# Filler matmuls on the tensor engine in the waiting gaps before the attention heads, around the second routing count, and before the routed expert tiles

A Trainium2 kernel in raw Bass, reviewed for correctness before it was run.

## The reference

~~~python
import numpy as np
import jax
import jax.numpy as jnp
def _softmax(x, axis=-1):
    return jax.nn.softmax(x, axis=axis)
def _gelu(x):
    return jax.nn.gelu(x, approximate=True)
def _silu(x):
    return jax.nn.silu(x)
def _sigmoid(x):
    return jax.nn.sigmoid(x)
def _layernorm(x, axis=-1, eps=1e-05):
    m = jnp.mean(x, axis=axis, keepdims=True)
    v = jnp.var(x, axis=axis, keepdims=True)
    return (x - m) / jnp.sqrt(v + eps)
def _scatter_add(tgt, idx, src, axis=0):
    return tgt.at[idx].add(src)
def _segment_sum(src, seg, n):
    return jax.ops.segment_sum(src, seg, n)
kernel_name = 'mk_decoder_preln_d1_seqx_r4_de38f0'
def setup_inputs(seed: int=0):
    np.random.seed(seed)
    _w = jnp.asarray
    def _rec_inputs():
        import jax
        import jax.numpy as jnp
        _rk = jax.random.key(seed)
        x = 7.22e-05 + 1 * jax.random.normal(jax.random.fold_in(_rk, 1), (2, 1024, 256), jnp.float32)
        _lenS = 1024 - jax.random.randint(jax.random.fold_in(_rk, 7), (2,), 0, max(1, 1024 // 4) + 1, jnp.int32)
        _lenS2 = 64 - jax.random.randint(jax.random.fold_in(_rk, 8), (2,), 0, max(1, 64 // 4) + 1, jnp.int32)
        _ctx_768P = jax.random.normal(jax.random.fold_in(_rk, 11), (2, 16, 192), jnp.float32)
        _ctx_768c = jax.random.dirichlet(jax.random.fold_in(_rk, 511), 0.3 * jnp.ones((16,), jnp.float32), (2, 64))
        _ctx_768t = jnp.einsum('bsk,bkd->bsd', _ctx_768c, _ctx_768P)
        _ctx_768t = _ctx_768t * jax.lax.rsqrt(jnp.mean(jnp.square(_ctx_768t)) + 1e-12) * 0.953939
        ctx_768 = 2.09791e-05 + 1.00001 * (_ctx_768t + 0.3 * jax.random.normal(jax.random.fold_in(_rk, 611), (2, 64, 192), jnp.float32))
        return (x, ctx_768)
    x, ctx_768 = _rec_inputs()
    def _L0_attn_setup():
        import jax, jax.numpy as jnp
        import numpy as np
        D_MODEL = 256
        N_HEADS = 16
        HEAD_DIM = D_MODEL // N_HEADS
        D_LATENT = 64
        LAMBDA_DECAY = 0.01
        TIME_STEP = 0.01
        CLAMP = 10000.0
        def _reference_tuple_inner(x, Wq, Wk, Wv, Wo, W_down_kv, W_up_k, W_up_v):
            B, S, _ = x.shape
            q = x @ Wq
            k = x @ Wk
            v = x @ Wv
            latent_kv = (k + v) @ W_down_kv
            k_rec = latent_kv @ W_up_k
            v_rec = latent_kv @ W_up_v
            def heads(t):
                return t.reshape(B, S, N_HEADS, HEAD_DIM).transpose(0, 2, 1, 3)
            qh, kh, vh = (heads(q), heads(k_rec), heads(v_rec))
            scale = 1.0 / (jnp.sqrt(jnp.float32(D_MODEL)) + 1e-08)
            scores = jnp.einsum('bhqd,bhkd->bhqk', qh, kh) * scale
            scores = jnp.clip(jnp.nan_to_num(scores, nan=-1000000000.0), -CLAMP, CLAMP)
            idx = jnp.arange(S, dtype=jnp.float32)
            decay = jnp.exp(-LAMBDA_DECAY * TIME_STEP * jnp.abs(idx[:, None] - idx[None, :]))
            scores = scores * decay[None, None, :, :]
            scores = jnp.clip(jnp.nan_to_num(scores, nan=-1000000000.0), -CLAMP, CLAMP)
            attn = jax.nn.softmax(scores, axis=-1)
            out = jnp.einsum('bhqk,bhkd->bhqd', attn, vh)
            out = out.transpose(0, 2, 1, 3).reshape(B, S, D_MODEL)
            return (out @ Wo, latent_kv)
        key = jax.random.key(seed)
        ks = jax.random.split(key, 8)
        B, S = (2, 512)
        def w(k, i, o):
            return jax.random.normal(k, (i, o), dtype=jnp.float32) * 0.02
        return {'x': jax.random.normal(ks[0], (B, S, D_MODEL), dtype=jnp.float32), 'Wq': w(ks[1], D_MODEL, D_MODEL), 'Wk': w(ks[2], D_MODEL, D_MODEL), 'Wv': w(ks[3], D_MODEL, D_MODEL), 'Wo': w(ks[4], D_MODEL, D_MODEL), 'W_down_kv': w(ks[5], D_MODEL, D_LATENT), 'W_up_k': w(ks[6], D_LATENT, D_MODEL), 'W_up_v': w(ks[7], D_LATENT, D_MODEL)}
    _L0_attn_all = _L0_attn_setup()
    _L0_attn_in = {k: v for k, v in _L0_attn_all.items() if k in ('Wq', 'Wk', 'Wv', 'Wo', 'W_down_kv', 'W_up_k', 'W_up_v')}
    del _L0_attn_all
    def _L0_xattn_setup():
        import jax, jax.numpy as jnp
        import numpy as np
        NUM_HEADS = 16
        key = jax.random.key(seed)
        ks = jax.random.split(key, 8)
        dim, cond_dim = (256, 192)
        B, N, condN = (4, 512, 256)
        s = lambda k, shp, fan: jax.random.normal(k, shp, dtype=jnp.float32) * fan ** (-0.5)
        return {'x': jax.random.normal(ks[0], (B, N, dim), dtype=jnp.float32), 'cond': jax.random.normal(ks[1], (B, condN, cond_dim), dtype=jnp.float32), 'q_w': s(ks[2], (dim, dim), dim), 'q_b': jnp.zeros((dim,), jnp.float32), 'kv_w': s(ks[3], (cond_dim, 2 * dim), cond_dim), 'kv_b': jnp.zeros((2 * dim,), jnp.float32), 'proj_w': s(ks[4], (dim, dim), dim), 'proj_b': jnp.zeros((dim,), jnp.float32)}
    _L0_xattn_all = _L0_xattn_setup()
    _L0_xattn_in = {k: v for k, v in _L0_xattn_all.items() if k in ('q_w', 'q_b', 'kv_w', 'kv_b', 'proj_w', 'proj_b')}
    del _L0_xattn_all
    def _L0_ffn_setup():
        import jax, jax.numpy as jnp
        import numpy as np
        B, S, D = (2, 512, 256)
        E, K, F = (16, 2, 128)
        FS = 256
        key = jax.random.key(seed)
        ks = jax.random.split(key, 8)
        def w(k, shape, fan_in):
            return jax.random.normal(k, shape, jnp.float32) / np.sqrt(fan_in).astype(np.float32)
        return {'x': jax.random.normal(ks[0], (B, S, D), jnp.float32), 'Wr': w(ks[1], (D, E), D), 'Wg': w(ks[2], (E, D, F), D), 'Wu': w(ks[3], (E, D, F), D), 'Wd': w(ks[4], (E, F, D), F), 'Sg': w(ks[5], (D, FS), D), 'Su': w(ks[6], (D, FS), D), 'Sd': w(ks[7], (FS, D), FS)}
    _L0_ffn_all = _L0_ffn_setup()
    _L0_ffn_in = {k: v for k, v in _L0_ffn_all.items() if k in ('Wr', 'Wg', 'Wu', 'Wd', 'Sg', 'Su', 'Sd')}
    del _L0_ffn_all
    return {'x': x, 'ctx_768': ctx_768, 'L0_attn_Wq': _L0_attn_in['Wq'], 'L0_attn_Wk': _L0_attn_in['Wk'], 'L0_attn_Wv': _L0_attn_in['Wv'], 'L0_attn_Wo': _L0_attn_in['Wo'], 'L0_attn_W_down_kv': _L0_attn_in['W_down_kv'], 'L0_attn_W_up_k': _L0_attn_in['W_up_k'], 'L0_attn_W_up_v': _L0_attn_in['W_up_v'], 'L0_xattn_q_w': _L0_xattn_in['q_w'], 'L0_xattn_q_b': _L0_xattn_in['q_b'], 'L0_xattn_kv_w': _L0_xattn_in['kv_w'], 'L0_xattn_kv_b': _L0_xattn_in['kv_b'], 'L0_xattn_proj_w': _L0_xattn_in['proj_w'], 'L0_xattn_proj_b': _L0_xattn_in['proj_b'], 'L0_ffn_Wr': _L0_ffn_in['Wr'], 'L0_ffn_Wg': _L0_ffn_in['Wg'], 'L0_ffn_Wu': _L0_ffn_in['Wu'], 'L0_ffn_Wd': _L0_ffn_in['Wd'], 'L0_ffn_Sg': _L0_ffn_in['Sg'], 'L0_ffn_Su': _L0_ffn_in['Su'], 'L0_ffn_Sd': _L0_ffn_in['Sd']}
def reference(x, ctx_768, L0_attn_Wq, L0_attn_Wk, L0_attn_Wv, L0_attn_Wo, L0_attn_W_down_kv, L0_attn_W_up_k, L0_attn_W_up_v, L0_xattn_q_w, L0_xattn_q_b, L0_xattn_kv_w, L0_xattn_kv_b, L0_xattn_proj_w, L0_xattn_proj_b, L0_ffn_Wr, L0_ffn_Wg, L0_ffn_Wu, L0_ffn_Wd, L0_ffn_Sg, L0_ffn_Su, L0_ffn_Sd):
    import jax
    import jax.numpy as jnp
    def _L0_attn_ref(x, Wq, Wk, Wv, Wo, W_down_kv, W_up_k, W_up_v):
        import jax, jax.numpy as jnp
        import numpy as np
        D_MODEL = 256
        N_HEADS = 16
        HEAD_DIM = D_MODEL // N_HEADS
        D_LATENT = 64
        LAMBDA_DECAY = 0.01
        TIME_STEP = 0.01
        CLAMP = 10000.0
        def _reference_tuple_inner(x, Wq, Wk, Wv, Wo, W_down_kv, W_up_k, W_up_v):
            B, S, _ = x.shape
            q = x @ Wq
            k = x @ Wk
            v = x @ Wv
            latent_kv = (k + v) @ W_down_kv
            k_rec = latent_kv @ W_up_k
            v_rec = latent_kv @ W_up_v
            def heads(t):
                return t.reshape(B, S, N_HEADS, HEAD_DIM).transpose(0, 2, 1, 3)
            qh, kh, vh = (heads(q), heads(k_rec), heads(v_rec))
            scale = 1.0 / (jnp.sqrt(jnp.float32(D_MODEL)) + 1e-08)
            scores = jnp.einsum('bhqd,bhkd->bhqk', qh, kh) * scale
            scores = jnp.clip(jnp.nan_to_num(scores, nan=-1000000000.0), -CLAMP, CLAMP)
            idx = jnp.arange(S, dtype=jnp.float32)
            decay = jnp.exp(-LAMBDA_DECAY * TIME_STEP * jnp.abs(idx[:, None] - idx[None, :]))
            scores = scores * decay[None, None, :, :]
            scores = jnp.clip(jnp.nan_to_num(scores, nan=-1000000000.0), -CLAMP, CLAMP)
            attn = jax.nn.softmax(scores, axis=-1)
            out = jnp.einsum('bhqk,bhkd->bhqd', attn, vh)
            out = out.transpose(0, 2, 1, 3).reshape(B, S, D_MODEL)
            return (out @ Wo, latent_kv)
        return _reference_tuple_inner(x, Wq, Wk, Wv, Wo, W_down_kv, W_up_k, W_up_v)[0]
    def _L0_xattn_ref(x, cond, q_w, q_b, kv_w, kv_b, proj_w, proj_b):
        import jax, jax.numpy as jnp
        import numpy as np
        NUM_HEADS = 16
        B, N, C = x.shape
        condN = cond.shape[1]
        H = NUM_HEADS
        hd = C // H
        scale = hd ** (-0.5)
        q = (x @ q_w + q_b).reshape(B, N, H, hd).transpose(0, 2, 1, 3)
        kv = (cond @ kv_w + kv_b).reshape(B, condN, 2, H, hd)
        k = kv[:, :, 0].transpose(0, 2, 1, 3)
        v = kv[:, :, 1].transpose(0, 2, 1, 3)
        attn = jnp.einsum('bhnd,bhmd->bhnm', q * scale, k)
        attn = jax.nn.softmax(attn, axis=-1)
        out = jnp.einsum('bhnm,bhmd->bhnd', attn, v)
        out = out.transpose(0, 2, 1, 3).reshape(B, N, C)
        return out @ proj_w + proj_b
    def _L0_ffn_ref(x, Wr, Wg, Wu, Wd, Sg, Su, Sd):
        import jax, jax.numpy as jnp
        import numpy as np
        B, S, D = (2, 512, 256)
        E, K, F = (16, 2, 128)
        FS = 256
        b, s, d = x.shape
        T = b * s
        xf = x.reshape(T, d)
        shared = jax.nn.silu(xf @ Sg) * (xf @ Su) @ Sd
        probs = jax.nn.softmax(xf @ Wr, axis=-1)
        topk_p, topk_i = jax.lax.top_k(probs, K)
        n_exp = Wr.shape[1]
        cw = jnp.zeros((T, n_exp), x.dtype).at[jnp.arange(T)[:, None], topk_i].add(topk_p)
        def step(acc, ew):
            wg, wu, wd, c = ew
            y = jax.nn.silu(xf @ wg) * (xf @ wu) @ wd
            return (acc + y * c[:, None], None)
        routed, _ = jax.lax.scan(step, jnp.zeros_like(xf), (Wg, Wu, Wd, cw.T))
        return (routed + shared).reshape(b, s, d)
    x = x + _L0_attn_ref(_layernorm(x, axis=-1), L0_attn_Wq, L0_attn_Wk, L0_attn_Wv, L0_attn_Wo, L0_attn_W_down_kv, L0_attn_W_up_k, L0_attn_W_up_v)
    x = x + _L0_xattn_ref(_layernorm(x, axis=-1), ctx_768, L0_xattn_q_w, L0_xattn_q_b, L0_xattn_kv_w, L0_xattn_kv_b, L0_xattn_proj_w, L0_xattn_proj_b)
    x = x + _L0_ffn_ref(_layernorm(x, axis=-1), L0_ffn_Wr, L0_ffn_Wg, L0_ffn_Wu, L0_ffn_Wd, L0_ffn_Sg, L0_ffn_Su, L0_ffn_Sd)
    return x
_drawn_inputs = setup_inputs
def setup_inputs(seed=0):
    import zlib
    import numpy as np
    out = dict(_drawn_inputs(seed))
    spreads = {'L0_xattn_q_b': (0.0, 0.8), 'L0_xattn_kv_b': (0.0, 0.8), 'L0_xattn_proj_b': (0.0, 0.8)}
    factors = {'L0_attn_Wq': 8.0,
     'L0_attn_Wk': 8.0,
     'L0_attn_Wv': 8.0,
     'L0_attn_Wo': 8.0,
     'L0_attn_W_down_kv': 8.0,
     'L0_attn_W_up_k': 8.0,
     'L0_attn_W_up_v': 8.0,
     'ctx_768': 2.934,
     'L0_xattn_q_w': 6.502,
     'L0_ffn_Wr': 8.0,
     'L0_ffn_Wg': 8.0,
     'L0_ffn_Wu': 7.896,
     'L0_ffn_Wd': 7.943,
     'L0_ffn_Sg': 8.0,
     'L0_ffn_Su': 8.0,
     'L0_ffn_Sd': 8.0}
    for name, (base, spread) in spreads.items():
        noise = np.random.default_rng([zlib.crc32(name.encode()), seed]).standard_normal(out[name].shape)
        drawn = base * np.exp(spread * noise) if base else spread * noise
        out[name] = jnp.asarray(drawn.astype(out[name].dtype))
    for name, factor in factors.items():
        out[name] = (out[name] * factor).astype(out[name].dtype)
    return out
~~~

## The kernel before

This version passed the check below.

Parts that the change does not touch are left out, as marked.

~~~python
from contextlib import ExitStack
import concourse.bass as bass
from concourse import mybir
ALU = mybir.AluOpType
ACT = mybir.ActivationFunctionType
F32 = mybir.dt.float32
BF16 = mybir.dt.bfloat16
I32 = mybir.dt.int32
U32 = mybir.dt.uint32
AX_X = mybir.AxisListType.X
RMAX = bass.bass_isa.ReduceOp.max
ds = bass.ds
P = 128
B, S, D = 2, 1024, 256
T = B * S
TILES = T // P
CT = 4
CHUNK = CT * P
HCHUNK = CHUNK // 2
NCHUNK = T // CHUNK
KD = D // P
H, HD = 16, 16
HH = P // HD
ST = S // P
LAT = 64
CS, CD = 64, 192
E_ROUTED, F = 16, 128
FS = 256
WCOLS = KD * F * 2 + D
TOPK = 2
SLOT_TILES = TOPK * T // P + E_ROUTED - 1
PAIRS = TOPK * TILES
CLAMP = 10000.0
DECAY = 0.01 * 0.01
EPS = 1e-5
ATTN_SCALE = 1.0 / 16.0
X_SCALE = HD ** -0.5
NPART = 3
NPROD = 6
SROWS = NPROD * HD
PRODUCTS = ((0, 0, 0, 1, 1, 2), (0, 1, 2, 0, 1, 0))
NB = 2 * (SROWS // HD)
UNITS = B * KD
NH = 8
HW = T // NH
HT = HW // P
QUADS = 4
SPAN = 72.0
SPAN_LOW = 70.0
SHIFT = 56.0
NSTACK = 3
VAL_MIN, VAL_MAX = 0.1, 1000.0
def decoder_layer(nc, x, ctx_in, wq, wk, wv, wo, w_down, w_up_k, w_up_v, xq_w, xq_b, xkv_w, xkv_b,
                  xproj_w, xproj_b, wr, wg, wu, wd, sg, su, sd, out):
    with ExitStack() as stack:
        def sb(name, shape, dt=F32):
            return stack.enter_context(nc.sbuf_tensor(name, shape, dt))
        def sem(name):
            return stack.enter_context(nc.semaphore(name))
        ps = stack.enter_context(nc.psum_tensor("ps", [P, 8, 512], F32))
# ... lines 61 to 167 left out
        TE = TILES * E_ROUTED
# ... lines 169 to 192 left out
        zeros = wcur[:].rearrange("p a n -> p (a n)")[:, KD * CHUNK:KD * CHUNK + D]
        ones_bf = sb("ones_bf", [P, P], BF16)
        not_before = sb("not_before", [P, P], BF16)
        earlier = obT[:].rearrange("p (a e) -> p a e", e=E_ROUTED)
# ... lines 197 to 222 left out
        x_slots = nc.dram_tensor("x_slots", [SLOT_TILES * P, D], F32, kind="Internal").ap()
        y_tok = nc.dram_tensor("y_tok", [P + TOPK * T + SLOT_TILES * P, D], F32, kind="Internal").ap()
# ... lines 225 to 292 left out
        NW = 6
        LN0 = NCHUNK + 1
        RING = 2
        PIECES = (0, 4, 8, 9, 11, 13, 15, 16)
        NPIECE = len(PIECES) - 1
        NFIRST = 2
        FIRST_TILES = TOPK * T // 2 // P + E_ROUTED - 1
        LOAD_STEP = FIRST_TILES + 4
        COMB_STEP = LOAD_STEP + 3
        OUT_BANK = (0, 2, 6, 6, 6, 6, 6, 6)
        T3_BANK = (6, 6, 6, 7, 7, 5, 5, 4)
        HALF = TILES // 2
# ... lines 305 to 308 left out
        def _(sp):
# ... lines 310 to 327 left out
            with nc.allow_non_contiguous_dma("biases, one channel to a partition"):
                sp.dma_start(xkb_sb[:], xkv_b[0:D].rearrange("(k p) -> p k", p=P)).then_inc(s_ctx_in, 16)
                sp.dma_start(xqb_sb[:], xq_b.rearrange("(k p) -> p k", p=P)).then_inc(s_w, 16)
                sp.dma_start(wr_sb[:], wr.rearrange("(k p) n -> p k n", p=P)).then_inc(s_w, 16)
            sp.dma_start(projb[:], xproj_b.rearrange("(a n) -> a n", a=1).to_broadcast([P, D])).then_inc(s_w, 16)
            sp.dma_start(wo_sb[:], wo.rearrange("(k p) n -> p k n", p=P)).then_inc(s_w, 16)
            sp.dma_start(xq_sb[:], xq_w.rearrange("(k p) n -> p k n", p=P)).then_inc(s_w, 16)
            sp.dma_start(xproj_sb[:], xproj_w.rearrange("(k p) n -> p k n", p=P)).then_inc(s_w, 16)
            sp.wait_ge(s_zero, 1)
            sp.dma_start(x_slots.rearrange("(n p) d -> p n d", p=P), zeros.unsqueeze(1).to_broadcast([P, SLOT_TILES, D]))\
                .then_inc(s_zero, 16)
            def load_head(u, j, ts=(0, 1)):
# ... lines 340 to 400 left out
        def _(pool):
# ... lines 402 to 406 left out
            nc.gpsimd.memset(xv_pair[:], 0.0).then_inc(s_const, 1)
            nc.gpsimd.memset(ones_bf[:], 1.0).then_inc(s_const, 1)
            nc.gpsimd.memset(not_before[:], -1.0).then_inc(s_tri, 1)
            nc.gpsimd.memset(zeros, 0.0).then_inc(s_zero, 1)
# ... lines 411 to 468 left out
            for h in range(NH):
# ... lines 470 to 478 left out
                pool.wait_ge(s_n2, h + 1)
                nc.gpsimd.tensor_tensor(rh, rh, projb[:].unsqueeze(1).to_broadcast([P, HT, D]), ALU.add).then_inc(s_pb, 1)
            for h in range(NH - 2):
                pool.wait_ge(s_ln3, 1 if h < 3 else 2 if h < 4 else 3)
# ... lines 483 to 494 left out
                        n = HALF * (TOPK * g + r) + t % HALF
                        if n > 1:
                            pool.wait_ge(s_scatter[(n - 2) % 4], 16 * ((n - 2) // 4 + 1))
                        nc.gpsimd.indirect_dma_start(x_slots, bass.IndirectOffsetOnAxis(ap=place_i[:, r, t:t + 1], axis=0),
                                                     xe[:, t, :], None).then_inc(s_scatter[n % 4], 16)
            pool.wait_ge(s_dest, 2)
            for j in range(SLOT_TILES):
                pool.wait_ge(s_yt, j + 1)
                nc.gpsimd.indirect_dma_start(y_tok, bass.IndirectOffsetOnAxis(ap=dest_i[:, j:j + 1], axis=0),
                                             yt[j % 4], None).then_inc(s_yst[j % 4], 16)
        @block.tensor
        def _(pe):
            for s in (s_sc, s_pT_ps, s_o_ps):
                pe.sem_inc(s, 1)
            pe.wait_ge(s_const, 6)
            pe.wait_ge(s_pool, 8)
            pe.wait_ge(s_wkv, 1)
            for m in range(KD):
                for k in range(KD):
                    mm = nc.tensor.transpose(ps[:, 4, (m * KD + k) * P:(m * KD + k + 1) * P], wkv_sb[:, k, m * P:(m + 1) * P],
                                             ident[:])
            mm.then_inc(s_wd_ps, 1)
            pe.wait_ge(s_wd, 1)
            pe.wait_ge(s_wkv_in, 48)
            for k in range(KD):
                for m in range(KD):
                    mm = nc.tensor.matmul(ps[:, 5, k * LAT:(k + 1) * LAT], wkvT[:, m, k * P:(k + 1) * P], wdown_sb[:, m, :],
                                          start=(m == 0), stop=(m == KD - 1))
            mm.then_inc(s_wd_ps, 1)
            def chunk_in(c):
                pe.wait_ge(s_xn, c + 1)
                after(pe, s_lat, c)
                after(pe, s_nred, c - 2)
                for k in range(KD):
                    for t in range(CT):
                        mm = nc.tensor.transpose(ps[:, k, t * P:(t + 1) * P], xn[:, t, k * P:(k + 1) * P], ident[:])
                mm.then_inc(s_xnT_ps, 1)
            def latent(c):
                pe.wait_ge(s_xnT, c + 1)
                for k in range(KD):
                    for n in range(2):
                        mm = nc.tensor.matmul(ps[n * LAT:(n + 1) * LAT, 0, 0:HCHUNK], wkvd_sb[:, k, :],
                                              xnT[:, k, n * HCHUNK:(n + 1) * HCHUNK], start=(k == 0), stop=(k == KD - 1),
                                              tile_position=(0, n * LAT))
                mm.then_inc(s_lat_ps, 1)
            def queries(c):
                after(pe, s_q, 2 * c)
                for n in range(KD):
                    for k in range(KD):
                        mm = nc.tensor.matmul(ps[:, 2 + n, :], wq_sb[:, k, n * P:(n + 1) * P], xnT[:, k, :],
                                              start=(k == 0), stop=(k == KD - 1))
                mm.then_inc(s_q_ps, 1)
            def keys_up(c):
                pe.wait_ge(s_lat, c + 1)
                after(pe, s_k, (KD + 1) * c)
                for m in range(KD):
                    for n in range(2):
                        rows = slice(n * LAT, (n + 1) * LAT)
                        mm = nc.tensor.matmul(ps[:, 4 + n, m * HCHUNK:(m + 1) * HCHUNK], wup_sb[rows, 0, m * P:(m + 1) * P],
                                              latT[rows, :], start=True, stop=True, tile_position=(n * LAT, 0))
                mm.then_inc(s_k_ps, 1)
            def values_up(c):
                after(pe, s_v, 2 * c)
                for i in range(CT // 2):
                    for n in range(2):
                        rows = slice(n * LAT, (n + 1) * LAT)
                        mm = nc.tensor.matmul(ps[:, 6 + n, i * D:(i + 1) * D], latT[rows, i * P:(i + 1) * P],
                                              wup_sb[rows, 1, :], start=True, stop=True, tile_position=(n * LAT, 0))
                mm.then_inc(s_v_ps, 1)
            def norms(c):
                pe.wait_ge(s_q, 2 * (c + 1))
                pe.wait_ge(s_k, (KD + 1) * (c + 1))
                pe.wait_ge(s_xnT, min(c + 3, NCHUNK))
                after(pe, s_nred, c)
                for t in range(2):
                    for k in range(KD):
                        r = 2 * HD * (KD * t + k)
                        mm = nc.tensor.matmul(ps[r:r + 2 * HD, 1, :], head_ind_bf[:], squares[:, t, k, c * CHUNK:(c + 1) * CHUNK],
                                              start=True, stop=True, tile_position=(0, r))
                mm.then_inc(s_norm_ps, 1)
            pe.wait_ge(s_wd, 2)
            chunk_in(0)
            pe.wait_ge(s_wq_in, 16 * (1 + 2 * (P // LAT)))
            for c in range(NCHUNK):
                latent(c)
                queries(c)
                if c + 1 < NCHUNK:
                    chunk_in(c + 1)
                keys_up(c)
                values_up(c)
                if c > 0:
                    norms(c - 1)
            pe.wait_ge(s_ctx_in, 16 * 6)
            pe.wait_ge(s_q, 2 * NCHUNK)
            for b in range(B):
                nc.tensor.transpose(ps[:, 2, b * P:(b + 1) * P], ctx_sb[:, b, 0:P], ident[:])
                mm = nc.tensor.transpose(ps[0:CD - P, 3, b * P:(b + 1) * P], ctx_sb[:, b, P:CD], ident[:])
            mm.then_inc(s_cT_ps, 1)
            norms(NCHUNK - 1)
            pe.wait_ge(s_kmean, 1)
            nc.tensor.matmul(ps[0:2 * HD, 4, 0:B * KD], head_ind[:], ksq[:].rearrange("p b k -> p (b k)"),
                             start=True, stop=True).then_inc(s_kmean, 1)
            pe.wait_ge(s_cT, 2)
            pe.wait_ge(s_v, 2 * NCHUNK)
            pe.wait_ge(s_nred, NCHUNK)
            pe.wait_ge(s_flag, 1)
            short = pe.value_load(flag_i[0:1, 0:1], min_val=0, max_val=1)
            def head_scores(m, kt, g3):
                after(pe, s_exp, m - 2)
                first = kt // 4
                for g in (first, 1 - first):
                    nc.tensor.matmul(ps[:, score_bank(g3, kt) + g, :], kstack[g3][:, kt * P:(kt + 1) * P],
                                     qstack[g3][:, 1 - first, 512 * g:512 * (g + 1)], start=True, stop=True).then_inc(s_fs, 1)
            def weighted(n, m, kt, r):
                pe.wait_ge(s_exp, m + 1)
                if kt == 0:
                    pe.wait_ge(s_vcur, n + 1)
                    after(pe, s_ob, n - 1)
                for g in range(4):
                    out_g = ps[2 * HD * g:2 * HD * (g + 1), 6 + r, 0:256].rearrange("p (t q) -> p t q", q=2 * HD)
                    mm = nc.tensor.matmul(out_g, vcur[:, r, kt, :],
                                          pT_ring[kt % 4].rearrange("p (t g q) -> p g t q", g=4, q=2 * HD)[:, g, :, :],
                                          start=(kt == 0), stop=(kt == ST - 1), tile_position=(0, 2 * HD * g))
                mm.then_inc(s_pv, 1)
            def head_steps(n, r, g3, rounds, first=False):
                for kt in range(0, ST, 2):
                    m = ST * n + kt
                    if kt == 0:
                        pe.wait_ge(s_stack[g3], 16 * NB * (rounds + 1))
                    head_scores(m, kt, g3)
                    head_scores(m + 1, kt + 1, g3)
                    for back in (3, 2):
                        if kt >= back:
                            weighted(n, m - back, kt - back, r)
                        elif not first:
                            weighted(n - 1, m - back, ST + kt - back, 1 - r)
            def out_transposes_in(h):
                if h > 2:
                    pe.wait_ge(s_res, h)
                for k in range(KD):
                    for t in range(HT):
                        mm = nc.tensor.transpose(ps[:, OUT_BANK[h], k * HW + t * P:k * HW + (t + 1) * P],
                                                 att[:, HT * h + t, k * P:(k + 1) * P], ident[:])
                mm.then_inc(s_T1, 1)
            def project_out(h):
                pe.wait_ge(s_oT, h + 1)
                for t in range(HT):
                    for k in range(KD):
                        mm = nc.tensor.matmul(ps[:, OUT_BANK[h], t * D:(t + 1) * D],
                                              oT_cur[h % 2][:, k * HW + t * P:k * HW + (t + 1) * P],
                                              wo_sb[:, k, :], start=(k == 0), stop=(k == KD - 1))
                mm.then_inc(s_op, 1)
            def out_begin():
                pe.wait_ge(s_w, 16 * NW)
                out_transposes_in(0)
                out_transposes_in(1)
            def context_keys():
                for n in range(KD):
                    dst = ps[:, 4, n * P:(n + 1) * P].rearrange("p (b s) -> p b s", b=B)
                    nc.tensor.matmul(dst, xkv_hi[:, n * P:(n + 1) * P], ctxT_hi[:, :, 0:CS], start=True, stop=False)
                    mm = nc.tensor.matmul(dst, xkv_lo[:, n * P:(n + 1) * P], ctxT_lo[:, :, 0:CS], start=False, stop=True)
                mm.then_inc(s_ck_ps, 1)
            def context_values(b):
                dst = ps[:, 5, b * D:(b + 1) * D]
                nc.tensor.matmul(dst, ctxT_hi[:, b, :], xkv_hi[:, D:], start=True, stop=False)
                nc.tensor.matmul(dst, ctxT_lo[:, b, :], xkv_lo[:, D:], start=False, stop=False)
                mm = nc.tensor.matmul(dst, ones_row[:], brow[:], start=False, stop=True)
                if b == B - 1:
                    mm.then_inc(s_cv_ps, 1)
            def out_first():
                project_out(0)
                out_transposes_in(2)
                project_out(1)
                context_keys()
                context_values(0)
            with pe.If(short == 1):
                head_steps(0, 0, 0, 0, first=True)
                head_steps(1, 1, 1, 0)
                with pe.Fori(0, (B * H - 2) // 6) as i:
                    for h in range(2, 8):
                        head_steps(6 * i + h, h % 2, h % NSTACK, 2 * i + h // NSTACK)
                n = B * H - 1
                for kt in (ST - 3, ST - 2, ST - 1):
# ... lines 678 to 680 left out
            def scores(half, b, n, qt, odd):
                pe.wait_ge(s_qm, n * ST + qt + 2)
                pe.wait_ge(s_clip, n * ST + qt + 1)
                for g in range(2):
                    mm = nc.tensor.matmul(ps[:, 2 * odd + g, :], qm[:, odd * P:(odd + 1) * P],
                                          kT[:, ds(half, 1), ds(b * S + g * 512, 512)].rearrange("p a n -> p (a n)"),
                                          start=True, stop=True)
                mm.then_inc(s_sc, 1)
            with pe.If(short == 0):
# ... lines 690 to 731 left out
            def cross_scores(h):
# ... lines 733 to 738 left out
                for t in range(HT):
                    for k in range(KD):
                        for i in range(QUADS):
                            mm = nc.tensor.matmul(ps[:, i, (t * KD + k) * P:(t * KD + k + 1) * P],
                                                  xqT[group(i), k, h * HW + t * P:h * HW + (t + 1) * P],
                                                  xk_pair[group(i), b, k, :, :].rearrange("p e s -> p (e s)"),
                                                  start=True, stop=True, tile_position=(2 * HD * i, 0))
                mm.then_inc(s_xs, 1)
            def cross_maxima_in(h):
# ... lines 748 to 751 left out
            def cross_scores_in(h):
                pe.wait_ge(s_mT, h + 1)
                b = h * HT // ST
                for k in range(KD):
                    for i in range(QUADS):
                        nc.tensor.matmul(ps[:, i, k * HW:(k + 1) * HW], xk_pair[group(i), b, k, :, :].rearrange("p e s -> p (e s)"),
                                         xqT[group(i), k, h * HW:(h + 1) * HW], start=True, stop=False,
                                         tile_position=(2 * HD * i, 0))
                    for i in range(QUADS):
                        mm = nc.tensor.matmul(ps[:, i, k * HW:(k + 1) * HW], max_out[group(i), k, :, :].rearrange("p e s -> p (e s)"),
                                              maxT_cur[h % 2][group(i), :], start=False, stop=True,
                                              tile_position=(2 * HD * i, 0))
                mm.then_inc(s_xsT, 1)
            def cross_values(h):
# ... lines 766 to 770 left out
                for k in range(KD):
                    for i in range(QUADS):
                        mm = nc.tensor.matmul(ps[group(i), 5, k * HW:(k + 1) * HW], ones_pair[:], xpT_ring[h % 4][:, i, k, :],
                                              start=True, stop=True, tile_position=(0, 2 * HD * i))
                mm.then_inc(s_xsum, 1)
                after(pe, s_res2, h)
                for k in range(KD):
                    for i in range(QUADS):
                        mm = nc.tensor.matmul(ps[group(i), 4, k * HW:(k + 1) * HW], xv_pair[:, b, QUADS * k + i, :],
                                              xpT_ring[h % 4][:, i, k, :], start=True, stop=True, tile_position=(0, 2 * HD * i))
                mm.then_inc(s_xo, 1)
            def cross_project(h):
# ... lines 783 to 824 left out
            def counts(g):
# ... lines 826 to 829 left out
                for t in range(HALF * (g + 1)):
                    first = max(t - HALF * g, 0)
                    nc.tensor.matmul(ct[:, first:, :], ones_bf[:],
                                     picked[:, t:t + 1, :].to_broadcast([P, HALF + 1 - first, E_ROUTED]),
                                     start=(t == 0), stop=False)
                nc.tensor.matmul(ct[:, 0:HALF, :], not_before[:], picked[:, HALF * g:HALF * (g + 1), :],
                                 start=False, stop=True).then_inc(s_count_ps, 1)
            def gate_up(m, c):
                pe.wait_ge(s_wcur[m], 48)
                pe.wait_ge(s_fT, HT * (c + 1))
                after(pe, s_hid, KD * (c - 1) + m + 1)
                if c == 0:
                    pe.wait_ge(s_xp, NH)
                for a in range(2):
                    for k in range(KD):
                        mm = nc.tensor.matmul(ps[:, 2 * m + a, :], wcur[:, m, (2 * a + k) * F:(2 * a + k + 1) * F],
                                              fT[:, k, c * CHUNK:(c + 1) * CHUNK], start=(k == 0), stop=(k == KD - 1))
                mm.then_inc(s_gu, 1)
            def down(c):
                pe.wait_ge(s_hid, KD * (c + 1))
                if c == 0:
                    pe.wait_ge(s_fT, NH)
                    pe.wait_ge(s_res2, NH)
                after(pe, s_acc, c)
                for t in range(CT):
                    for m in range(KD):
                        mm = nc.tensor.matmul(ps[:, 4 + t // 2, (t % 2) * D:(t % 2 + 1) * D],
                                              hid[c % 2][:, m, t * P:(t + 1) * P], wcur[:, m, 4 * F:],
                                              start=(m == 0), stop=(m == KD - 1))
                mm.then_inc(s_y, 1)
            for h in range(NH + 1):
                if h < NH:
                    cross_in(h)
                if 2 < h + 2 < NH:
                    out_transposes_in(h + 2)
                if 0 <= h - 1 < NH:
                    cross_scores(h - 1)
                if h == NH:
                    router(1)
                if 0 <= h - 2 < NH:
                    cross_values(h - 2)
                if h == NH - 1:
                    expert_in(1)
                if h == NH:
                    router(2)
                if 0 <= h < NH:
                    cross_queries(h)
                if h == 0:
                    context_values(1)
                if 0 <= h - 1 < NH:
                    cross_maxima_in(h - 1)
                if h == NH - 1:
                    expert_in(2)
                if h == NH:
                    router(3)
                if h + 2 < NH:
                    project_out(h + 2)
                if 0 <= h - 1 < NH:
                    cross_scores_in(h - 1)
                if h == NH - 2:
                    expert_in(0)
                if h == NH - 1:
                    expert_in(3)
                    router(0)
                if 0 <= h - 2 < NH:
                    cross_project(h - 2)
            gate_up(0, 0)
            counts(0)
            cross_values(NH - 1)
            expert_in(4)
            gate_up(1, 0)
            cross_project(NH - 1)
            expert_in(5)
            router(4)
            router(5)
            gate_up(0, 1)
            expert_in(6)
            expert_in(7)
            router(6)
            router(7)
            gate_up(1, 1)
            counts(1)
            down(0)
            gate_up(0, 2)
            gate_up(1, 2)
            down(1)
            gate_up(0, 3)
            gate_up(1, 3)
            down(2)
            down(3)
            def destinations():
                for n in range(PAIRS):
                    i = pair_of(n)
                    mm = nc.tensor.matmul(ps[:, 6, dest_cols], row_hot[:, i, :], tile_hot[:, i, :, :].rearrange("p h n -> p (h n)"),
                                          start=(n == 0), stop=(n == PAIRS - 1))
                mm.then_inc(s_dest_ps, 1)
            pe.wait_ge(s_hot, PAIRS + PAIRS // 4)
            destinations()
            def tile_weights(j):
                return pe.value_load(owner_i[0:1, ds(j, 1)], min_val=0, max_val=(E_ROUTED - 1) * WCOLS)
            def tile_transposes(j, r):
                pe.wait_ge(s_xt[r], 16 * (j // 4 + 1))
                after(pe, s_tT, j - 1)
                for k in range(KD):
                    mm = nc.tensor.transpose(ps[:, r % 2, k * P:(k + 1) * P], xt[r][:, k * P:(k + 1) * P], ident[:])
                mm.then_inc(s_tT_ps, 1)
            def tile_gate_up(j, r, w):
                pe.wait_ge(s_tT, j + 1)
                after(pe, s_thid, j - 1)
                for k in range(KD):
                    mm = nc.tensor.matmul(ps[:, 2 + r % 2, 0:2 * F], xtT[r][:, k, :],
                                          wflat[:, ds(w + k * 2 * F, 2 * F)],
                                          start=(k == 0), stop=(k == KD - 1))
                mm.then_inc(s_tgu, 1)
            def tile_hidden_transpose(j, r):
                pe.wait_ge(s_thid, j + 1)
                after(pe, s_hT, j - 1)
                nc.tensor.transpose(ps[:, 4 + r % 2, 0:F], hid_s[r % 2], ident[:]).then_inc(s_hT_ps, 1)
            def tile_down(j, r, w):
                pe.wait_ge(s_hT, j + 1)
                after(pe, s_yt, j - 1)
                if isinstance(j, int) and j == 0:
                    pe.wait_ge(s_dest, 1)
                nc.tensor.matmul(ps[:, 6 + r % 2, 0:D], hT[r % 2],
                                 wflat[:, ds(w + 4 * F, D)], start=True, stop=True)\
                    .then_inc(s_ty_ps, 1)
            def tile_steps(first, n):
                w = {}
                for i in range(n):
                    j, peeled = first + i, isinstance(first, int)
                    if not peeled or j + 1 < SLOT_TILES:
                        w[i + 1] = tile_weights(j + 1)
                        tile_gate_up(j + 1, (i + 1) % 4, w[i + 1])
                    tile_hidden_transpose(j, i % 4)
                    if not peeled or j + 3 < SLOT_TILES:
                        tile_transposes(j + 3, (i + 3) % 4)
                    if not peeled or j > 0:
                        if i - 1 not in w:
                            w[i - 1] = tile_weights(j - 1)
                        tile_down(j - 1, (i - 1) % 4, w[i - 1])
            pe.wait_ge(s_wres, 48 * E_ROUTED)
            for j in range(3):
                tile_transposes(j, j)
            pe.wait_ge(s_owner, 1)
            tile_gate_up(0, 0, tile_weights(0))
            pe.wait_ge(s_acc, NCHUNK)
            tile_steps(0, 4)
            with pe.Fori(0, (SLOT_TILES - 7) // 8) as i:
                tile_steps(8 * i + 4, 8)
            tile_steps(SLOT_TILES - 3, 3)
            tile_down(SLOT_TILES - 1, 2, tile_weights(SLOT_TILES - 1))
        @block.scalar
        def _(act):
            for s in (s_std, s_prob, s_pT):
                act.sem_inc(s, 1)
            def two_banks(first):
                return ps[:, first:first + 2, :]
            def bring_in(function, place):
                nc.scalar.activation(act_scratch[:, place:place + 1], head_ind[:, 0:1], function)
            def root(c):
                act.wait_ge(s_var, c + 2)
                nc.scalar.activation(std[:, c * CT:(c + 1) * CT], std[:, c * CT:(c + 1) * CT], ACT.Sqrt).then_inc(s_std, 1)
            act.wait_ge(s_grow, 2)
            nc.scalar.activation(grow[0], pT[:, 0, :], ACT.Exp, scale=DECAY)
            nc.scalar.activation(grow[1], pT[:, 0, :], ACT.Exp, scale=-DECAY).then_inc(s_grow, 1)
            act.wait_ge(s_pool, 8)
            bring_in(ACT.Sqrt, 0)
            root(0)
            act.wait_ge(s_wd_ps, 1)
            nc.scalar.copy(wkvT.rearrange("p m n -> p (m n)"), ps[:, 4, :]).then_inc(s_wd, 1)
            act.wait_ge(s_wd_ps, 2)
            nc.scalar.copy(wkvd_sb, ps[:, 5, 0:KD * LAT].rearrange("p (k n) -> p k n", k=KD)).then_inc(s_wd, 1)
            def chunk_in(c):
                act.wait_ge(s_xnT_ps, c + 1)
                after(act, s_q_ps, c)
                nc.scalar.copy(xnT[:], two_banks(0)).then_inc(s_xnT, 1)
            def latent(c):
                act.wait_ge(s_lat_ps, c + 1)
                after(act, s_k_ps, c)
# ... lines 1009 to 1245 left out
        def _(dve):
# ... lines 1247 to 1297 left out
            def head_constants():
# ... lines 1299 to 1304 left out
                nc.vector.tensor_scalar(max_out[:].rearrange("p k e s -> p (k e) s"),
                                        row_in_group[:].unsqueeze(2).to_broadcast([P, 4, CS]), -1.0, None, ALU.mult)\
                    .then_inc(s_sel, 1)
            done = [0]
# ... lines 1309 to 1363 left out
            dve.wait_ge(s_reda, 1)
            nc.vector.tensor_tensor(fl[:, 0:2], reda[:, 0:1].to_broadcast([P, 2]), reda[:, 1:4:2], ALU.mult)
            nc.vector.tensor_scalar(fl[:, 2:3], reda[:, 4:5], CT * D * VAL_MIN ** 2, None, ALU.is_ge)
            nc.vector.tensor_scalar(fl[:, 3:4], reda[:, 4:5], VAL_MAX ** 2, None, ALU.is_le)
# ... lines 1368 to 1387 left out
            def normalise(n):
# ... lines 1389 to 1392 left out
                nc.vector.tensor_tensor(att[:, ds(n // H * ST, ST), ds(n % H * HD, HD)], o[:, :, 0:HD],
                                        rinv8[:].unsqueeze(2).to_broadcast([P, ST, HD]), ALU.mult)
            def head_values(n, r):
                after(dve, s_pv, ST * (n - 1))
# ... lines 1397 to 1408 left out
            with dve.If(short == 1):
                head_steps(0, 0, 0, first=True)
                head_steps(1, 1, 1)
                with dve.Fori(0, (B * H - 2) // 6) as i:
# ... lines 1413 to 1528 left out
            def choices(g):
                ts = slice(HALF * g, HALF * (g + 1))
                shape = [P, HALF, E_ROUTED]
                dve.wait_ge(s_lg_ps, NH // 2 * (g + 1))
                nc.vector.tensor_copy(logit[:, ts, :], ps[:, 6 + g, 0:HALF * E_ROUTED].rearrange("p (t e) -> p t e", e=E_ROUTED))
# ... lines 1534 to 1542 left out
                for r in range(TOPK):
                    nc.vector.tensor_tensor(pick[r][:, ts, :], eidx[:].unsqueeze(1).to_broadcast(shape),
                                            topf[:, ts, r:r + 1].to_broadcast(shape), ALU.is_equal)
                nc.vector.drain()
                nc.vector.tensor_tensor(picked[:, ts, :], pick[0][:, ts, :], pick[1][:, ts, :], ALU.add).then_inc(s_picked, 1)
            square = [P, E_ROUTED, E_ROUTED]
            counted = ps[:, 6, count_cols].rearrange("p (g t e) -> p g t e", g=2, e=E_ROUTED)
            def exclusive(tiles, first):
                nc.vector.drain()
                nc.vector.tensor_tensor(over, earlier, tiles.unsqueeze(1).to_broadcast(square), ALU.mult)
                nc.vector.drain()
                nc.vector.tensor_reduce(first, over, AX_X, ALU.add)
                nc.vector.drain()
            def places(g):
                ts = slice(HALF * g, HALF * (g + 1))
                shape = [P, HALF, E_ROUTED]
                ct = counted[:, g, :, :]
                def by_tile(row):
                    return row[:].unsqueeze(1).to_broadcast(shape)
                dve.wait_ge(s_count_ps, g + 1)
                nc.vector.tensor_tensor(over, ct[:, HALF, :].unsqueeze(2).to_broadcast(square),
                                        limit[:].unsqueeze(1).to_broadcast(square), ALU.is_gt)
                if g == 1:
                    nc.vector.tensor_tensor(mine[:, ts, :], ct[:, 0:HALF, :], by_tile(room), ALU.is_ge)
# ... lines 1567 to 1605 left out
            def hot(n):
                i = pair_of(n)
                t, r = i % TILES, i // TILES
                nc.vector.scalar_tensor_tensor(out=tile_hot[:, i, :, :], in0=jidx[:].unsqueeze(1).to_broadcast([P, 2, SLOT_TILES]),
                                               scalar=part_f[:, 1, r, t:t + 1],
                                               in1=high_low[:, i, :].unsqueeze(2).to_broadcast([P, 2, SLOT_TILES]),
                                               op0=ALU.is_equal, op1=ALU.mult).then_inc(s_hot, 1)
            def hots(first, last):
                for n in range(first, last):
                    hot(n)
            def ended_by(g, number):
                nc.vector.tensor_tensor(ended, jidx[:].unsqueeze(2).to_broadcast([P, SLOT_TILES, E_ROUTED]),
                                        stop[:, g, :].unsqueeze(1).to_broadcast([P, SLOT_TILES, E_ROUTED]), ALU.is_ge)
                nc.vector.drain()
                nc.vector.tensor_reduce(number, ended, AX_X, ALU.add)
# ... lines 1621 to 1631 left out
            def tables():
# ... lines 1633 to 1638 left out
                nc.vector.tensor_copy(high_low[:, :, 0], count_i[:, P:P + PAIRS])
                nc.vector.tensor_copy(high_low[:, :, 1], count_i[:, P + PAIRS:].to_broadcast([P, PAIRS]))
                nc.vector.tensor_scalar(limit[:], eidx[:], float(P), None, ALU.mult)
                square = [P, E_ROUTED, E_ROUTED]
                nc.vector.tensor_tensor(earlier, eidx[:].unsqueeze(2).to_broadcast(square),
                                        eidx[:].unsqueeze(1).to_broadcast(square), ALU.is_gt)
            dve.wait_ge(s_ones, 5)
            for h in range(-4, NH):
# ... lines 1647 to 1687 left out
            hidden(1, 0)
            nc.vector.tensor_tensor(wtop[:], top[:, :, 0:TOPK], top[:, :, 0:1].to_broadcast([P, TILES, TOPK]), ALU.subtract)
            nc.vector.tensor_tensor(below, logit, top[:, :, 0:1].to_broadcast([P, TILES, E_ROUTED]), ALU.subtract)\
                .then_inc(s_soft, 1)
            places(1)
# ... lines 1693 to 1729 left out
            nc.vector.drain()
            nc.vector.tensor_tensor(wtop[:], wtop[:], reinv[:].unsqueeze(2).to_broadcast([P, TILES, TOPK]), ALU.mult)\
                .then_inc(s_wtop, 1)
            dve.wait_ge(s_wtop, 1)
# ... lines 1734 to 1775 left out
_INS = ["x", "ctx_768", "L0_attn_Wq", "L0_attn_Wk", "L0_attn_Wv", "L0_attn_Wo", "L0_attn_W_down_kv", "L0_attn_W_up_k",
        "L0_attn_W_up_v", "L0_xattn_q_w", "L0_xattn_q_b", "L0_xattn_kv_w", "L0_xattn_kv_b", "L0_xattn_proj_w",
        "L0_xattn_proj_b", "L0_ffn_Wr", "L0_ffn_Wg", "L0_ffn_Wu", "L0_ffn_Wd", "L0_ffn_Sg", "L0_ffn_Su", "L0_ffn_Sd"]
_OUTS = [((B, S, D), "float32")]
def kernel(**inputs):
# ... lines 1781 to 1786 left out
    for name in _INS:
        a = _np.ascontiguousarray(inputs[name])
        arrays[f"in_{name}_dram"] = a
        args.append(nc.dram_tensor(f"in_{name}_dram", a.shape, _mybir.dt.from_np(a.dtype), kind="ExternalInput").ap())
    for i, (shape, dtype) in enumerate(_OUTS):
        dt = _mybir.dt.from_np(_np.dtype(dtype))
        args.append(nc.dram_tensor(f"out_{i}_dram", shape, dt, kind="ExternalOutput").ap())
# ... lines 1794 to 1797 left out
~~~

## The change

The tensor engine's clock drops when it idles, so the change fills known waits with throwaway matmuls that keep the array warm for the real work that follows. A helper, `keep_busy(n, target)`, multiplies the constant `ones_bf` by a broadcast of itself into PSUM columns whose contents nobody needs. It targets bank 0 before the attention heads, and the unused upper half of bank 7 before the second count and before the routed tiles. No semaphores are added and no real result is touched.

~~~diff
--- before.py
+++ after.py
@@ -571,8 +571,13 @@
                         r = 2 * HD * (KD * t + k)
                         mm = nc.tensor.matmul(ps[r:r + 2 * HD, 1, :], head_ind_bf[:], squares[:, t, k, c * CHUNK:(c + 1) * CHUNK],
                                               start=True, stop=True, tile_position=(0, r))
                 mm.then_inc(s_norm_ps, 1)
+            def keep_busy(n, target):
+                columns = target.shape[-1]
+                for _ in range(n):
+                    nc.tensor.matmul(target, ones_bf[:], ones_bf[:].unsqueeze(1).to_broadcast([P, columns // P, P]),
+                                     start=True, stop=True)
             pe.wait_ge(s_wd, 2)
             chunk_in(0)
             pe.wait_ge(s_wq_in, 16 * (1 + 2 * (P // LAT)))
             for c in range(NCHUNK):
@@ -589,12 +594,15 @@
             for b in range(B):
                 nc.tensor.transpose(ps[:, 2, b * P:(b + 1) * P], ctx_sb[:, b, 0:P], ident[:])
                 mm = nc.tensor.transpose(ps[0:CD - P, 3, b * P:(b + 1) * P], ctx_sb[:, b, P:CD], ident[:])
             mm.then_inc(s_cT_ps, 1)
+            keep_busy(5, ps[:, 0, :])
             norms(NCHUNK - 1)
+            keep_busy(2, ps[:, 0, :])
             pe.wait_ge(s_kmean, 1)
             nc.tensor.matmul(ps[0:2 * HD, 4, 0:B * KD], head_ind[:], ksq[:].rearrange("p b k -> p (b k)"),
                              start=True, stop=True).then_inc(s_kmean, 1)
+            keep_busy(12, ps[:, 0, :])
             pe.wait_ge(s_cT, 2)
             pe.wait_ge(s_v, 2 * NCHUNK)
             pe.wait_ge(s_nred, NCHUNK)
             pe.wait_ge(s_flag, 1)
@@ -907,8 +915,9 @@
             expert_in(7)
             router(6)
             router(7)
             gate_up(1, 1)
+            keep_busy(14, ps[:, 7, 256:])
             counts(1)
             down(0)
             gate_up(0, 2)
             gate_up(1, 2)
@@ -924,8 +933,9 @@
                                           start=(n == 0), stop=(n == PAIRS - 1))
                 mm.then_inc(s_dest_ps, 1)
             pe.wait_ge(s_hot, PAIRS + PAIRS // 4)
             destinations()
+            keep_busy(20, ps[:, 7, 256:])
             def tile_weights(j):
                 return pe.value_load(owner_i[0:1, ds(j, 1)], min_val=0, max_val=(E_ROUTED - 1) * WCOLS)
             def tile_transposes(j, r):
                 pe.wait_ge(s_xt[r], 16 * (j // 4 + 1))
~~~

## The check

The check is the build for the chip, then a run in the instruction-level simulator with its race detector on. The run must end, and the outputs must be finite and agree with the reference within bounds. The ways it can end:

A. it passes
B. a data race: two accesses to the same memory (SBUF, PSUM or DRAM) that nothing orders, a PSUM bank conflict among them
C. a semaphore race: a wait that different increments can meet, or an increment or clear that is not ordered with a wait and can change what the wait sees
D. deadlock or hang: instructions wait on each other for ever, whether the build finds the cycle, the simulator stops, or the run times out
E. NaN or inf turns up in an output or on the way
F. wrong values: finite, but they differ from the reference by more than the check allows
G. a read of memory that was never written or still holds another tile's data, or an access out of bounds
H. the build refuses the kernel: no space, an operand or instruction that the hardware rules do not allow, or a check of the builder such as low-precision accumulation
I. the chip stops the program with an error

## The review, before the run

**Operands.** `ones_bf` is set by a Pool memset that ends in `.then_inc(s_const, 1)`. PE begins with `pe.wait_ge(s_const, 6)`. Most of Pool's other `s_const` increments are not shown. If the total is six, the earlier first use of `ones_bf` is covered. Both operands are bf16, the output is fp32, and N is 512 or 256, within one bank.

**Shapes.** `target` is 2-D, `[P, 512]` or `[P, 256]`, while the moving operand is 3-D, `[P, 4, P]` or `[P, 2, P]`. Element counts agree. Elsewhere the kernel matches ranks: `dst` in `context_keys` and `out_g` in `weighted` are rearranged to 3-D, and `tile_hot` is flattened. A builder that compares shapes rather than sizes would refuse this call. A zero-step moving operand is already used in `counts`.

**Bank 0, first three calls.** The last writers are `chunk_in` and `latent`. `keys_up(NCHUNK-1)` has already waited for `s_lat >= NCHUNK`, so the final latent copy out of bank 0 is finished. The context transposes use banks 2 and 3, `norms` uses bank 1, and the key-mean matmul uses bank 4. The next writers of bank 0 are on PE, in order. Readers of the scores wait on `s_fs` or `s_sc`, raised by later PE matmuls, so they also cover the fillers. This looks safe.

**Written bits.** `start=True` clears the bits of the whole bank, as the Trainium skill's PSUM page states. No accumulation is open in bank 0 at those calls. At the fourth call, `router(7)` has been issued, so the bank 7 logits groups should be closed. The `counts` accumulation, with `start=(t == 0)`, is in bank 6 and unaffected.

**Bank 7, `keep_busy(14, ps[:, 7, 256:])`.** This place deserves the least trust. `choices(1)` on DVE reads `ps[:, 6 + g, 0:HALF * E_ROUTED]`, which is bank 7, columns 0 to 127. Disjoint columns do not help, because the same PSUM page makes bank and quadrant the collision unit. DVE's read must therefore be ordered before the fillers.

`choices(1)` starts at `s_lg_ps >= 8`, raised by `router(7)`. PE then runs `gate_up(1, 1)`, whose `after(pe, s_hid, KD * (c - 1) + m + 1)` waits for 2. With arguments `(m, c)`, as in `gate_up`, `hidden(1, 0)` produces that second increment. The DVE text places `hidden(1, 0)` just before the `wtop` subtraction, which reads `top` for all sixteen tiles. So `choices(1)` must precede `hidden(1, 0)`, and `s_hid >= 2` then implies that the logits were copied.

If `hidden` instead took `(c, m)`, the wait would be met by an earlier call. The fillers could then run against the logits read, which is a bank conflict. Starting at column 256 protects only the data. The `(m, c)` reading matches the PE naming, so the order probably holds.

**Bank 7, `expert_in(3)` and `expert_in(4)`.** `T3_BANK` puts these in bank 7. `gate_up(1, 1)` waits for `s_fT >= 4`. `router(4)` already writes bank 7 after `expert_in(4)`, so the existing code must order that copy.

**Bank 7, `keep_busy(20, ...)`.** `pe.wait_ge(s_hot, PAIRS + PAIRS // 4)` is far past the logits copy. The destinations read from bank 6. `tile_down` writes columns 0 to 255 of banks 6 and 7 later, on PE. This is safe.

**Semaphores and liveness.** The helper neither waits nor increments, and it does not rebind `mm`, so every `then_inc` stays on its matmul. Counts are unchanged and no cycle is added.

**Values.** Filler results of 128.0 are finite. They are either overwritten by a `start=True` matmul or never read.

Chances: A 0.50, B 0.29, C 0.02, D 0.01, E 0.01, F 0.03, G 0.02, H 0.11, I 0.01.

Forecast: A

## The result

The version failed with a data race.

~~~text
PsumBankConflict: PSUM bank conflict (core 0): DVE READ(ps) and the earlier PE WRITE(ps) both use PSUM bank 7, partitions 0-31, and nothing orders them: the earlier instruction is PE instruction #2349 and engine DVE is only synchronized with PE instructions through #2335. Two engines may not access one 2048-byte PSUM bank within the same 32-partition quadrant at the same time, reads included and whether or not their bytes overlap (here partitions 0-127 on PE and 0-127 on DVE): the bank is one single-ported RAM per partition and the hardware does not arbitrate. On trn2 the NEFF runs to completion and NRT reports TRAINIUM_NC_ERROR_TYPE_PSUM_COLLISION (NRT_EXEC_COMPLETED_WITH_ERR, code 1004), a colliding read can return corrupted data and a colliding Activation or DVE write is mostly dropped; measured for every pairing of a PE write, an Activation read or write and a DVE read or write in one block, clean across quadrants and across banks. Order the two with a semaphore wait, or put them on different banks. (neuron-cc's scheduler fences such pairs, in a pass concourse does not run; Tile serializes the accesses to each PSUM bank.)
Prior Instruction I-3247 :  PE Matmult out=[dt.float32@ps_set+3840:[[4096, 128], [1, 256]]] in=[dt.bfloat16@ones_bf_set:[[128, 128], [0, 2], [1, 128]], dt.bfloat16@ones_bf_set:[[128, 128], [1, 128]]] start_tensor_calc=True stop_tensor_calc=True tile_size=(128, 128) tile_position=(0, 0) 
Current Instruction I-6790 : DVE TensorCopy wait:S[s_lg_ps]>=8 out=[dt.float32@pT_set+1152:[[2048, 128], [1, 128]]] in=[dt.float32@ps_set+3584:[[4096, 128], [1, 128]]] 
~~~

## The repair

A later version passed the same check. Against the failing version:

~~~diff
--- before.py
+++ after.py
@@ -910,19 +910,19 @@
             expert_in(5)
             router(4)
             router(5)
             gate_up(0, 1)
             expert_in(6)
             expert_in(7)
             router(6)
             router(7)
             gate_up(1, 1)
-            keep_busy(14, ps[:, 7, 256:])
+            keep_busy(7, ps[:, 5, :])
             counts(1)
             down(0)
             gate_up(0, 2)
             gate_up(1, 2)
             down(1)
             gate_up(0, 3)
             gate_up(1, 3)
             down(2)
             down(3)
~~~

## Why

**The two accesses.** The tool names a PE matmul that writes `ps_set+3840` for 256 columns with `ones_bf` as both operands. Since 3840 = 7 × 512 + 256, the target is `ps[:, 7, 256:]`, so this is a filler.

The other side is a DVE copy of 128 columns from `ps_set+3584` = 7 × 512, waiting on `s_lg_ps>=8`. That is `choices(1)`: its wait is `NH // 2 * (g + 1)` = 8, and its source is `ps[:, 6 + g, 0:HALF * E_ROUTED]`, bank 7, columns 0 to 127. The columns do not overlap, but the bank and the partitions are the same, and that is what the checker tests.

**Which call.** Two calls target `ps[:, 7, 256:]`. The reported write is 14 PE instructions past the last one DVE is synchronized with. It therefore belongs to `keep_busy(14, ps[:, 7, 256:])`: the call with 20 comes after `counts(1)`, four `down` calls and the 32 matmuls of `destinations()`. The repair agrees, since it leaves the call with 20 alone.

**Order of events.** PE issues `router(7)`, `gate_up(1, 1)`, the fillers, then `counts(1)`. DVE's wait for eight makes its copy follow the routers. Nothing makes the fillers follow the copy.

The only wait before them that could have done so is in `gate_up(1, 1)`: `after(pe, s_hid, KD * (c - 1) + m + 1)`, with value 2. The tool reports the filler as the earlier instruction, so PE had already passed that point when the copy came. The second `s_hid` increment therefore does not come after the copy, if `after` is a plain wait. A signature `hidden(c, m)` would explain this: `hidden(1, 0)` would then be the third increment, and the second would come from a call earlier in the DVE program. That definition is not shown.

A signal certainly raised after the copy is `s_picked`, at the end of `choices(1)`. Its result `picked` is first needed on PE in `counts(1)`, after the fillers. The fillers can therefore run while DVE runs `choices(1)`, whose first operation reads bank 7.

**The repair.** The one changed line becomes `keep_busy(7, ps[:, 5, :])`. Seven matmuls of 512 columns stream as many columns as fourteen of 256, which is 3584. The new bank is what matters: the logits copy shares no bank with the fillers, so the conflicting access is gone. This is a cure, not a way of hiding the report.

Bank 5 is free there in the passing run. Its next PE writer is `down(0)`, through `4 + t // 2`, which starts its groups with `start=(m == 0)` and so overwrites the filler values. The code that orders earlier readers of bank 5 is partly left out, and the run stands in for it.

**Unrelated lines.** The three bank 0 calls and `keep_busy(20, ps[:, 7, 256:])` are unchanged in the version that passes. The last one follows `pe.wait_ge(s_hot, PAIRS + PAIRS // 4)`, a wait for 40 increments. `hot` on DVE raises `s_hot`, but the lines that call `hots`, and any other source of the increments, are left out, so the passing run stands in for their place after the copy.

**Not settled.** The evidence does not show which of the fourteen fillers is #2349, since the counting of waits as instructions is not shown. Nor does it show the signature of `hidden`. Keeping bank 7 and adding a PE wait on a DVE increment after the copy should also remove the conflict, but that was not run.

## On a chip

It can do harm on the chip. The Trainium skill's page "PSUM — Partial Sum Buffer" reports that a TensorE write and a VectorE read of one bank and quadrant, disjoint columns included, raise a collision error (status 1004), and that colliding reads mostly return wrong data. Here that data would be the router logits that pick the experts; whether the two meet in a given run depends on timing.

## The review in hindsight

The review singled out the right call, the right bank, the right DVE read and the right rule, and gave B 0.29. It also wrote down what would make it fail: "If `hidden` instead took `(c, m)`, the wait would be met by an earlier call."

The step that went wrong is "The `(m, c)` reading matches the PE naming, so the order probably holds." The parameter order of a DVE helper whose definition is left out was taken from a PE helper. The safety of the whole call rested on that guess.

The printed code offered a test of it. `choices(1)` ends by raising `s_picked`, and `picked` is the result of it that `counts(1)` uses. Under the review's reading, `choices(1)` stands before `hidden(1, 0)` on DVE, and `gate_up(1, 1)` has waited for `hidden(1, 0)`. Then `picked` would be complete before the fillers start, and PE would have no wait for it to fill.

The change puts fourteen filler matmuls exactly there. That fits better with `choices(1)` still running, and its first operation is the bank 7 copy. This is not proof, but it points against the reading chosen.

The remaining checks, on bank 0, the late bank 7 call, the shapes and the semaphores, agree with the run that passed.

## What to carry to other kernels

When filler work is added to a gap, ask which engine the gap waits for and which PSUM banks that engine, or any other, reads or writes meanwhile. Look for a bank that no other engine accesses in that interval, because unused columns of a bank that is being accessed still conflict in the same quadrants. Check too that the bank holds no open accumulation and that the target columns hold no result still needed. For each filler, name a wait already passed whose increment comes after the last access to that bank by another engine, and the order that keeps the next such access after the filler; a wait whose place in the other engine's program is only guessed does not count.
